# A change to a kernel

A Trainium2 kernel in Tile for eight cores. Each change is traced through the code before it is run; then its result is given, and at the end why.

## The inputs

From the reference program:

~~~python
kernel_name = 'mk_prb_d1_jaxref_r4_aa847f'
_drawn_inputs = setup_float32
def setup_float32(seed: int=0):
    np.random.seed(seed)
    _w = jnp.asarray
    def _L0_attn_setup():
        import jax, jax.numpy as jnp
        import numpy as np
        import math
        THETA = 500.0
        SCALE = 1.0
        NUM_HEADS = 16
        def apply_rope(t, theta=THETA, scale=SCALE):
            D = t.shape[-1]
            L = t.shape[-2]
            half = D // 2
            freqs = 1.0 / theta ** (jnp.arange(half, dtype=jnp.float32) / half)
            angles = scale * jnp.arange(L, dtype=jnp.float32)[:, None] * freqs[None, :]
            cos = jnp.cos(angles)
            sin = jnp.sin(angles)
            t1, t2 = (t[..., :half], t[..., half:])
            return jnp.concatenate([t1 * cos - t2 * sin, t1 * sin + t2 * cos], axis=-1)
        key = jax.random.key(0)
        k1, k2, k3 = jax.random.split(key, 3)
        B, L, Dm = (2, 1024, 256)
        x = jax.random.normal(k1, (B, L, Dm), dtype=jnp.float32)
        w_qkv = jax.random.normal(k2, (Dm, 3 * Dm), dtype=jnp.float32) * (1.0 / math.sqrt(Dm))
        b_qkv = jnp.zeros((3 * Dm,), dtype=jnp.float32)
        w_out = jax.random.normal(k3, (Dm, Dm), dtype=jnp.float32) * (1.0 / math.sqrt(Dm))
        b_out = jnp.zeros((Dm,), dtype=jnp.float32)
        return {'x': x, 'w_qkv': w_qkv, 'b_qkv': b_qkv, 'w_out': w_out, 'b_out': b_out}
    _L0_attn_in = _L0_attn_setup()
    def _L0_ffn_setup():
        import jax, jax.numpy as jnp
        import numpy as np
        B, S, D, T = (4, 1024, 256, 8)
        key = jax.random.key(0)
        k1, k2, k3, k4 = jax.random.split(key, 4)
        x = jax.random.normal(k1, (B, S, D), dtype=jnp.float32)
        tile_sigs = jax.random.normal(k2, (T, D), dtype=jnp.float32)
        bound = 1.0 / np.sqrt(D)
        W = jax.random.uniform(k3, (T, D, D), minval=-bound, maxval=bound, dtype=jnp.float32)
        b = jax.random.uniform(k4, (T, D), minval=-bound, maxval=bound, dtype=jnp.float32)
        return {'x': x, 'tile_sigs': tile_sigs, 'W': W, 'b': b}
    _L0_ffn_in = _L0_ffn_setup()
    _d = {'L0_attn_x': _L0_attn_in['x'], 'L0_attn_w_qkv': _L0_attn_in['w_qkv'], 'L0_attn_b_qkv': _L0_attn_in['b_qkv'], 'L0_attn_w_out': _L0_attn_in['w_out'], 'L0_attn_b_out': _L0_attn_in['b_out'], 'L0_ffn_tile_sigs': _L0_ffn_in['tile_sigs'], 'L0_ffn_W': _L0_ffn_in['W'], 'L0_ffn_b': _L0_ffn_in['b']}
    _x0 = _d['L0_attn_x']
    _d['L0_attn_x'] = jax.random.normal(jax.random.fold_in(jax.random.key(0), 1), (2, 2048, 256), dtype=_x0.dtype)
    del _x0
    return _d
def setup_float32(seed=0):
    import zlib
    import numpy as np
    out = dict(_drawn_inputs(seed))
    spreads = {'L0_attn_b_qkv': (0.0, 0.1), 'L0_attn_b_out': (0.0, 0.1)}
    factors = {}
    for name, (base, spread) in spreads.items():
        noise = np.random.default_rng([zlib.crc32(name.encode()), seed]).standard_normal(out[name].shape)
        drawn = base * np.exp(spread * noise) if base else spread * noise
        out[name] = jnp.asarray(drawn.astype(out[name].dtype))
    for name, factor in factors.items():
        out[name] = (out[name] * factor).astype(out[name].dtype)
    return out
def setup_inputs():
    return {k: jnp.asarray(v).astype(jnp.bfloat16) for k, v in setup_float32(0).items()}
~~~

## The kernel

This version passes the check below.

~~~python
import numpy as np
import ml_dtypes
from contextlib import ExitStack
import concourse.bass as bass
import concourse.tile as tile
from concourse import mybir
from concourse.replica_groups import get_cc_xor_peer_info
dt = mybir.dt
A = mybir.AluOpType
AF = mybir.ActivationFunctionType
BF = dt.bfloat16
F32 = dt.float32
PSUM = bass.MemoryType.PSUM
ET = mybir.EngineType
L = 2048
D = 256
H = 16
NCH = 4
QB = 256
SAFE = 57600.0
BLK = ((0, 256), (256, 128), (384, 128))
NB = len(BLK)
def input_shard_spec():
    return {"L0_attn_x": ("core_a", None, None)}
def _rope_table():
    half = 8
    freqs = (1.0 / np.float32(500.0) ** (np.arange(half, dtype=np.float32) / np.float32(half))).astype(np.float32)
    ang = (np.arange(L, dtype=np.float32)[:, None] * freqs[None, :]).astype(np.float32)
    cos, sin = np.cos(ang), np.sin(ang)
    i = np.arange(128) % 8
    blk = (np.arange(128) % 32) // 8
    tab = np.empty((NCH, 128, 512), np.float32)
    for g in range(NCH):
        tok = np.concatenate([g * 512 + 4 * np.arange(128) + j for j in range(4)])
        c, s = cos[tok].T[i], sin[tok].T[i]
        b = blk[:, None]
        tab[g] = np.where(b < 2, c, np.where(b == 2, s, -s))
    return tab.astype(ml_dtypes.bfloat16)
def _rope_sum():
    m = np.zeros((128, 128), np.float32)
    for s in range(4):
        for i in range(8):
            for ob, ibs in ((0, (0, 3)), (1, (1, 2)), (2, (1, 2)), (3, (0, 3))):
                for ib in ibs:
                    m[32 * s + 8 * ib + i, 32 * s + 8 * ob + i] = 1.0
    return m.astype(ml_dtypes.bfloat16)
def kernel(tc, ins, outs):
    nc = tc.nc
    x = ins["L0_attn_x"][0]
    wqkv = ins["L0_attn_w_qkv"]
    bqkv = ins["L0_attn_b_qkv"]
    wout = ins["L0_attn_w_out"]
    bout = ins["L0_attn_b_out"]
    sigs = ins["L0_ffn_tile_sigs"]
    W = ins["L0_ffn_W"]
    fb = ins["L0_ffn_b"]
    out = outs[0]
    tk_d = nc.inline_tensor(_rope_table(), name="ropetab")
    cm = np.zeros((128, 416), np.float32)
    cm[:, 0:128] = np.eye(128)
    cm = cm.astype(ml_dtypes.bfloat16)
    even = (np.arange(128) // 32) % 2 == 0
    cm[:, 128:256] = _rope_sum() * even
    cm[:, 256:384] = _rope_sum() * ~even
    cm[:, 384:416] = (np.arange(128)[:, None] // 32) == (np.arange(32)[None, :] % 4)
    cm_d = nc.inline_tensor(cm, name="cmats")
    im = np.zeros((128, 16), np.float32)
    im[:, 0:8] = np.arange(8)
    im[:, 8] = np.arange(128) % 32 >= 16
    im[:, 10] = 1e-5
    for h in range(4):
        im[:, 12 + h] = np.arange(128) // 32 == h
    iota_d = nc.inline_tensor(im, name="iota8")
    with ExitStack() as es:
        cp = es.enter_context(tc.tile_pool(name="const", bufs=1))
        wk = es.enter_context(tc.tile_pool(name="work", bufs=2))
        pp = es.enter_context(tc.tile_pool(name="pbuf", bufs=7))
        ps = es.enter_context(tc.tile_pool(name="ps", bufs=2, space=PSUM))
        pa = es.enter_context(tc.tile_pool(name="pa", bufs=2, space=PSUM))
        pacc = es.enter_context(tc.tile_pool(name="pacc", bufs=1, space=PSUM))
        def aux(shape=(128, 512), dtype=F32):
            return pa.tile(list(shape), dtype, name="aux", tag="aux")
        es.enter_context(tc.manual_schedule(engines={ET.PE, ET.DVE, ET.Pool, ET.Activation}))
        pid = nc.sync.partition_id()
        xs = [cp.tile([128, 4, D], BF, name=f"xs{g}") for g in range(NCH)]
        tk = [cp.tile([128, 512], BF, name=f"tk{g}") for g in range(NCH)]
        chunk = [(pid + g) % 4 for g in range(NCH)]
        def load_x(g):
            nc.sync.dma_start(out=xs[g][:], in_=x[bass.ds(chunk[g] * 512, 512), :].rearrange("(p j) d -> p j d", j=4))
        def load_tk(g):
            nc.sync.dma_start(out=tk[g][:], in_=tk_d[bass.ds(chunk[g], 1), :, :][0])
        cmt = cp.tile([128, 416], BF, name="cmt")
        ident = cmt[:, 0:128]
        rsum = [cmt[:, 128:256], cmt[:, 256:384]]
        bones = cmt[:, 384:416]
        wq_s = cp.tile([128, 2, 768], BF, name="wq_s")
        bq1 = cp.tile([1, 768], BF, name="bq1")
        im_s = cp.tile([128, 16], F32, name="im_s")
        iota = im_s[:, 0:8]
        for hx in range(2):
            nc.sync.dma_start(out=xs[0][:, 2 * hx:2 * hx + 2],
                              in_=x[bass.ds(chunk[0] * 512, 512), :].rearrange("(p j) d -> p j d", j=4)[:, 2 * hx:2 * hx + 2])
        nc.scalar.dma_start(out=wq_s[:, :, 0:512], in_=wqkv[:, 0:512].rearrange("(c p) n -> p c n", p=128))
        nc.scalar.dma_start(out=bq1[:], in_=bqkv[:].unsqueeze(0))
        nc.scalar.dma_start(out=im_s[:], in_=iota_d[:, :])
        nc.scalar.dma_start(out=cmt[:], in_=cm_d[:, :])
        load_tk(0)
        nc.sync.dma_start(out=wq_s[:, :, 512:768], in_=wqkv[:, 512:768].rearrange("(c p) n -> p c n", p=128))
        warm = cp.tile([128, 512], BF, name="warm")
        nc.vector.memset(warm[:], 1.0)
        ones = cp.tile([128, 128], BF, name="ones_s")
        nc.vector.memset(ones[:], 1.0)
        mhalf = cp.tile([128, 4], F32, name="mhalf")
        nc.gpsimd.memset(mhalf[:], -0.5)
        for g in range(1, NCH):
            load_x(g)
            load_tk(g)
        sg_s = cp.tile([8, D], BF, name="sg_s")
        nc.sync.dma_start(out=sg_s[:], in_=sigs[:, :])
        wo = cp.tile([128, 2, D], BF, name="wo")
        nc.sync.dma_start(out=wo[:], in_=wout[:, :].rearrange("(c p) n -> p c n", p=128))
        w2 = cp.tile([128, 2, 8, D], BF, name="w2")
        for c in range(2):
            nc.sync.dma_start(out=w2[:, c], in_=W[:, c * 128:(c + 1) * 128, :].rearrange("t p e -> p t e"))
        fb9 = cp.tile([128, D], BF, name="fb9")
        ohx = cp.tile([128, 4, 128], BF, name="ohx")
        ohT = cp.tile([128, 4, 128], BF, name="ohT")
        bo1 = cp.tile([1, D], BF, name="bo1")
        vt = [cp.tile([128, 4, H, 32], BF, name=f"vt{g}") for g in range(NCH)]
        kT = [cp.tile([128, 4, 512], BF, name=f"kT{g}") for g in range(NCH)]
        qzu = [cp.tile([128, 4, 512], BF, name=f"qz{u}") for u in range(2)]
        xnT = [cp.tile([128, 2, 512], BF, name=f"xnT{g}") for g in range(NCH)]
        mv0 = cp.tile([128, 4, 2], F32, name="mv0")
        bcol = cp.tile([128, 8], F32, name="bcol")
        wE = cp.tile([128, 2, 2, H, 2, 16], BF, name="wE")
        bE = cp.tile([1, 2, H, 2, 16], BF, name="bE")
        def dup_view(t, off):
            return t[:, off:off + 256].rearrange("p (h i) -> p h i", h=H).unsqueeze(2).to_broadcast([t.shape[0], H, 2, 16])
        for w in range(2):
            nc.gpsimd.tensor_copy(bE[:, w], dup_view(bq1, 256 * w))
        wEf = wE[:].rearrange("p c w h a i -> p c w (h a i)")
        bEf = bE[:].rearrange("p w h a i -> p w (h a i)")
        xnb = [cp.tile([128, 4, D], BF, name=f"xnb{g}") for g in range(NCH)]
        def ln_stats(g, js, mv):
            st = wk.tile([128, 4, 6], F32, name="st")
            for j in js:
                nc.vector.bn_stats(st[:, j], xs[g][:, j])
            for j in js:
                nc.vector.bn_aggr(mv[:, j], st[:, j])
        def ln_pool(g, js, mv):
            a, b = js[0], js[-1] + 1
            n = b - a
            ve = wk.tile([128, 4], F32, name="ve")
            nc.gpsimd.tensor_scalar(ve[:, 0:n], mv[:, a:b, 1], 1.0, 1e-5, A.mult, A.add)
            rstd = wk.tile([128, 4], F32, name="rstd")
            nc.gpsimd.tensor_tensor(rstd[:, 0:n], ve[:, 0:n], mhalf[:, 0:n], A.pow)
            nm = wk.tile([128, 4], F32, name="nm")
            nc.gpsimd.tensor_tensor(nm[:, 0:n], mv[:, a:b, 0], rstd[:, 0:n], A.mult)
            nc.gpsimd.tensor_scalar(nm[:, 0:n], nm[:, 0:n], -1.0, 0.0, A.mult, A.add)
            for i, j in enumerate(js):
                nc.gpsimd.tensor_scalar(xnb[g][:, j], xs[g][:, j], rstd[:, i:i + 1], nm[:, i:i + 1], A.mult, A.add)
        mvg = {g: cp.tile([128, 4, 2], F32, name=f"mvg{g}") for g in range(1, NCH)}
        def ln_steps(g):
            out = [lambda j=j: ln_stats(g, (j,), mvg[g]) for j in range(4)]
            out.append(lambda: (ln_pool(g, range(4), mvg[g]), vones(g)))
            return out
        def transp(dst, src, js):
            n = len(js)
            tp = aux((128, 2, n, 128), BF)
            for c in range(2):
                for i, j in enumerate(js):
                    nc.tensor.transpose(tp[:, c, i], src[:, j, c * 128:(c + 1) * 128], ident)
            nc.vector.tensor_copy(dst[:, :, js[0] * 128:(js[-1] + 1) * 128], tp[:].rearrange("p c j t -> p c (j t)"))
        def proj_k(g, c, t0=0, t1=512):
            kp = aux((128, t1 - t0))
            for dc in range(2):
                nc.tensor.matmul(kp[:], wEf[:, dc, 1, 128 * c:128 * (c + 1)], xnT[g][:, dc, t0:t1], start=dc == 0, stop=dc == 1)
            nc.vector.scalar_tensor_tensor(kT[g][:, c, t0:t1], kp[:], bcol[:, 4 + c:5 + c], tk[g][:, t0:t1], A.add, A.mult)
        qub = {}
        def proj_q(c, b):
            t0, t1 = b * QB, (b + 1) * QB
            qp = aux((128, QB))
            for dc in range(2):
                nc.tensor.matmul(qp[:], wEf[:, dc, 0, 128 * c:128 * (c + 1)], xnT[0][:, dc, t0:t1], start=dc == 0, stop=dc == 1)
            qub[c, b] = cp.tile([128, QB], BF, name=f"qu{c}_{b}")
            nc.vector.scalar_tensor_tensor(qub[c, b][:], qp[:], bcol[:, c:c + 1], tk[0][:, t0:t1], A.add, A.mult)
        def rope_q(c, b, fast=False):
            t0, t1 = b * QB, (b + 1) * QB
            q2 = aux((128, 2, QB))
            for u in range(2):
                nc.tensor.matmul(q2[:, u], rsum[u], qub[c, b][:], start=True, stop=True)
            if fast:
                nc.vector.tensor_copy(qzu[0][:, c, t0:t1], q2[:, 0])
                nc.scalar.copy(qzu[1][:, c, t0:t1], q2[:, 1])
            else:
                for u in range(2):
                    nc.vector.tensor_copy(qzu[u][:, c, t0:t1], q2[:, u])
        def proj_v(g, jp):
            vp = aux((128, 2, 256))
            for jj in range(2):
                j = 2 * jp + jj
                for dc in range(2):
                    nc.tensor.matmul(vp[:, jj], xnT[g][:, dc, j * 128:(j + 1) * 128], wq_s[:, dc, 512:768], start=dc == 0, stop=dc == 1)
            nc.vector.tensor_copy(vt[g][:, 2 * jp:2 * jp + 2, :, 0:16], vp[:].rearrange("p j (h i) -> p j h i", h=H))
        def vones(g):
            nc.gpsimd.memset(vt[g][:, :, :, 16:32], 1.0)
        def bias_cols():
            bp = aux((128, 8))
            for w in range(2):
                for c in range(4):
                    nc.tensor.matmul(bp[:, 4 * w + c:4 * w + c + 1], bEf[:, w, 128 * c:128 * (c + 1)], ones[0:1, 0:1], start=True, stop=True)
            return bp
        base = cp.tile([128, 4, D], F32, name="base")
        oh = cp.tile([128, 4, 8], F32, name="oh")
        sT = cp.tile([128, 2, 8], BF, name="sT")
        xT = cp.tile([128, 2, 512], BF, name="xT")
        nmean = cp.tile([128, 4], F32, name="nmean")
        ssum = cp.tile([128, 8], F32, name="ssum")
        sgn = cp.tile([8, D], BF, name="sgn")
        sgl = cp.tile([8, D], BF, name="sgl")
        def ffn_init():
            nc.gpsimd.memset(fb9[:], 0.0)
            nc.gpsimd.memset(ohx[:], 0.0)
            nc.gpsimd.memset(ohx[:, :, 0:1], 1.0)
            nc.sync.dma_start(out=fb9[1:9, :], in_=fb[:, :])
            nc.sync.dma_start(out=bo1[:], in_=bout[:].unsqueeze(0))
            nc.vector.tensor_scalar(sgn[:], sg_s[:], 0.0, None, A.is_gt)
            nc.vector.tensor_scalar(sgl[:], sg_s[:], 0.0, None, A.is_lt)
            nc.vector.tensor_tensor(sgn[:], sgn[:], sgl[:], A.subtract)
        def ffn_sign():
            sp = aux((128, 2, 8), BF)
            for c in range(2):
                nc.tensor.transpose(sp[:, c], sgn[:, c * 128:(c + 1) * 128], ident[0:8, 0:8])
            nc.vector.tensor_copy(sT[:], sp[:])
        scr = cp.tile([128, 4, 8], F32, name="scr")
        m8 = cp.tile([128, 4, 8], F32, name="m8")
        i8 = cp.tile([128, 4, 8], dt.uint32, name="i8")
        fi = cp.tile([128, 4], F32, name="fi")
        def route_a():
            rp = aux((128, 5, 8))
            for c in range(2):
                nc.tensor.matmul(rp[:, 4], ones[:], sT[:, c], start=c == 0, stop=c == 1)
            for j in range(4):
                for c in range(2):
                    nc.tensor.matmul(rp[:, j], xT[:, c, j * 128:(j + 1) * 128], sT[:, c], start=c == 0, stop=c == 1)
            nc.vector.tensor_copy(ssum[:], rp[:, 4])
            nc.vector.tensor_scalar(nmean[:], mv0[:, :, 0], -1.0, None, A.mult)
            for j in range(4):
                nc.vector.scalar_tensor_tensor(scr[:, j], ssum[:], nmean[:, j:j + 1], rp[:, j], A.mult, A.add)
        def route_b():
            for j in range(4):
                nc.vector.max_with_indices(m8[:, j], i8[:, j], scr[:, j])
        def route_c():
            nc.vector.tensor_copy(fi[:], i8[:, :, 0])
            for j in range(4):
                nc.vector.tensor_scalar(oh[:, j], iota, fi[:, j:j + 1], None, A.is_equal)
            nc.vector.tensor_copy(ohx[:, :, 1:9], oh[:])
        def ffn_oht():
            op = aux((128, 4, 128), BF)
            for j in range(4):
                nc.tensor.transpose(op[:, j], ohx[:, j], ident)
            nc.vector.tensor_copy(ohT[:], op[:])
        def ffn_part(j, q):
            yp = aux((128, 2, 256))
            for dc in range(2):
                nc.tensor.matmul(yp[:], xnT[0][:, dc, j * 128:(j + 1) * 128], w2[:, dc, 2 * q:2 * q + 2], start=dc == 0, stop=dc == 1)
            for u in range(2):
                t = 2 * q + u
                prev = xs[0][:, j] if t == 0 else base[:, j]
                nc.vector.scalar_tensor_tensor(base[:, j], yp[:, u], oh[:, j, t:t + 1], prev, A.mult, A.add)
        bvc = cp.tile([128, 2], BF, name="bvc")
        def out_bias_a():
            bvp = aux((128, 2))
            for c in range(2):
                nc.tensor.matmul(bvp[:, c:c + 1], bq1[:, 512 + 128 * c:640 + 128 * c], ones[0:1, 0:1], start=True, stop=True)
            nc.vector.tensor_copy(bvc[:], bvp[:])
        def out_bias_b():
            bop = aux((1, 256))
            for c in range(2):
                nc.tensor.matmul(bop[:], bvc[:, c:c + 1], wo[:, c], start=c == 0, stop=c == 1)
            nc.vector.tensor_tensor(fb9[0:1, :], bop[:], bo1[:], A.add)
        def tiles_of(qn, jp):
            return (2 * jp, 2 * jp + 1) if qn == 256 else (0, 1, 2, 3)
        def attn_unit(b, g, c, jp, sp):
            q0, qn = BLK[b]
            sc = ps.tile([128, 1024], F32, name="slot", tag="slot")
            for t, j in enumerate(tiles_of(qn, jp)):
                for r in range(2):
                    nc.tensor.matmul(
                        sc[:, r * 512 + t * qn:r * 512 + (t + 1) * qn],
                        kT[g][64 * r:64 * r + 64, c, j * 128:(j + 1) * 128],
                        qzu[sp][64 * r:64 * r + 64, c, q0:q0 + qn],
                        start=True, stop=True, tile_position=(64 * r, 0))
            p = pp.tile([128, 1024], BF, name="pexp")
            nc.scalar.activation(p[:], sc[:], AF.Exp, scale=0.25)
            return p
        def attn_pv(acc, p2, b, g, c, jp):
            qn = BLK[b][1]
            for t, j in enumerate(tiles_of(qn, jp)):
                for s in range(4):
                    u = s // 2
                    nc.tensor.matmul(
                        acc[32 * s:32 * s + 32, c * qn:(c + 1) * qn],
                        vt[g][:, j, 4 * c + s],
                        p2[s % 2][:, u * 512 + t * qn:u * 512 + (t + 1) * qn],
                        start=(g == 0 and j == 0 and c * qn % 512 == 0),
                        stop=(g == NCH - 1 and j == 3),
                        tile_position=(0, 32 * s), skip_group_check=True)
        oN = {}
        aSb = {}
        def grab(acc, b, c):
            qn = BLK[b][1]
            aSb[b, c] = cp.tile([128, qn], BF, name=f"aS{b}_{c}")
            nc.vector.tensor_copy(aSb[b, c][:], acc[:, c * qn:(c + 1) * qn])
        def norm_c(b, *cs):
            nh = BLK[b][1] // 128
            n = len(cs)
            tp = aux((128, n, nh, 128), BF)
            for i, c in enumerate(cs):
                for h in range(nh):
                    nc.tensor.transpose(tp[:, i, h], aSb[b, c][:, h * 128:(h + 1) * 128], ident)
            rl = wk.tile([128, n, nh, 4], F32, name="rl")
            if cs[0] == 0:
                oN[b] = cp.tile([128, nh, 4, 4, 16], BF, name=f"oN{b}")
            tv = tp[:].rearrange("p n h (s e) -> p (n h s) e", s=4)
            rv_ = rl[:].rearrange("p n h s -> p (n h s)")
            nc.vector.reciprocal(rv_, tv[:, :, 16])
            for i, c in enumerate(cs):
                nc.vector.tensor_tensor(oN[b][:, :, c], tp[:, i].rearrange("p h (s e) -> p h s e", s=4)[:, :, :, 0:16],
                                        rl[:, i].unsqueeze(3).to_broadcast([128, nh, 4, 16]), A.mult)
        oT = {}
        def back_t(b, *ccs):
            nh = BLK[b][1] // 128
            n = len(ccs)
            tp = aux((128, n, nh, 128), BF)
            for i, cc in enumerate(ccs):
                for h in range(nh):
                    nc.tensor.transpose(tp[:, i, h], oN[b][:, h, 2 * cc:2 * cc + 2].rearrange("p c s i -> p (c s i)"), ident)
            if ccs[0] == 0:
                oT[b] = cp.tile([128, 2, nh, 128], BF, name=f"oT{b}")
            nc.vector.tensor_tensor(oT[b][:, ccs[0]:ccs[-1] + 1], tp[:], fbT[b][:, ccs[0]:ccs[-1] + 1], A.add)
        res = [cp.tile([128, qn // 128, D], BF, name=f"res{b}") for b, (q0, qn) in enumerate(BLK)]
        recv = [cp.tile([128, 8, qn // 128 * D], BF, name=f"recv{b}") for b, (q0, qn) in enumerate(BLK)]
        ov = out.rearrange("b l d -> (b l) d").rearrange("(r p j) d -> p r j d", r=8, j=4)
        opt = {}
        def out_pre(b, last=False):
            t0, nh = BLK[b][0] // 128, BLK[b][1] // 128
            if last:
                o2 = ps.tile([128, 1024], F32, name="slot", tag="slot")
                opt[b] = [o2[:, 0:256]]
            else:
                o2 = aux((128, nh, 256))
                opt[b] = [o2[:, t] for t in range(nh)]
            for t in range(nh):
                nc.tensor.matmul(opt[b][t], ohT[:, t0 + t], fb9[:], start=True, stop=False)
                nc.tensor.matmul(opt[b][t], oT[b][:, 0, t], wo[:, 0], start=False, stop=False)
                if not last:
                    nc.tensor.matmul(opt[b][t], oT[b][:, 1, t], wo[:, 1], start=False, stop=True)
        def out_fin(b, last=False):
            t0, nh = BLK[b][0] // 128, BLK[b][1] // 128
            if last:
                nc.tensor.matmul(opt[b][0], oT[b][:, 1, 0], wo[:, 1], start=False, stop=True)
            for t in range(nh):
                nc.vector.tensor_tensor(res[b][:, t], opt[b][t], base[:, t0 + t], A.add)
        fbT = [cp.tile([128, 2, qn // 128, 128], BF, name=f"fbT{b}") for b, (q0, qn) in enumerate(BLK)]
        sq = [cp.tile([128, 4, 512], BF, name=f"sq{g}") for g in range(NCH + 1)]
        nrm = cp.tile([128, NCH + 1], F32, name="nrm")
        kmx = cp.tile([128, 1], F32, name="kmx")
        okc = cp.tile([128, 1], BF, name="okc")
        cnt = cp.tile([1, 1], dt.int32, name="cnt")
        def square_k(g):
            for c in range(4):
                nc.gpsimd.tensor_tensor(sq[g][:, c], kT[g][:, c], kT[g][:, c], A.mult)
        def square_q(b):
            for c in range(4):
                nc.gpsimd.tensor_tensor(sq[NCH][:, c, b * QB:(b + 1) * QB], qub[c, b][:], qub[c, b][:], A.mult)
        def bound(i):
            bp = aux()
            for c in range(4):
                nc.tensor.matmul(bp[32 * c:32 * c + 32, :], bones, sq[i][:, c], start=True, stop=True,
                                 tile_position=(0, 32 * c), skip_group_check=True)
            nc.vector.reduce_max(nrm[:, i:i + 1], bp[:], axis=mybir.AxisListType.X)
        def bound_ok():
            nc.vector.reduce_max(kmx[:], nrm[:, 0:NCH], axis=mybir.AxisListType.X)
            nc.vector.tensor_scalar(okc[:], nrm[:, NCH:NCH + 1], kmx[:], SAFE, A.mult, A.is_le)
        def bound_count():
            fp = aux((1, 1))
            nc.tensor.matmul(fp[:], okc[:], ones[:, 0:1], start=True, stop=True)
            nc.vector.tensor_copy(cnt[:], fp[:])
        def true_max_path(live_p, live_acc):
            fbN = cp.tile([128, 4, 16, 16], BF, name="fbN")
            ks = cp.tile([128, 4, 512], BF, name="ks")
            vs = cp.tile([128, 16, 32], BF, name="vs")
            qs = cp.tile([128, 128], BF, name="qs")
            pT = cp.tile([128, 16, 128], BF, name="pT")
            m2 = cp.tile([128, 4], F32, name="m2")
            with tc.For_i(0, 4) as c:
                with tc.For_i(0, 4) as hs:
                    with tc.For_i(0, 4) as i:
                        for g in range(NCH):
                            nc.scalar.copy(ks[:, g], kT[g][:, bass.ds(c, 1), :][:, 0])
                            nc.vector.tensor_copy(vs[:, 4 * g:4 * g + 4], vt[g][:, :, bass.ds(c * 4 + hs, 1), :][:, :, 0])
                        nc.vector.tensor_tensor(qs[:], qzu[0][:, bass.ds(c, 1), bass.ds(i * 128, 128)][:, 0],
                                                qzu[1][:, bass.ds(c, 1), bass.ds(i * 128, 128)][:, 0], A.add)
                        nc.vector.tensor_scalar(qs[:], qs[:], im_s[:, bass.ds(hs + 12, 1)], None, A.mult)
                        sl = [ps.tile([128, 1024], F32, name="slot", tag="slot") for _ in range(2)]
                        for g in range(NCH):
                            nc.tensor.matmul(sl[g // 2][:, (g % 2) * 512:(g % 2 + 1) * 512], qs[:], ks[:, g], start=True, stop=True)
                        for k in range(2):
                            nc.vector.reduce_max(m2[:, k:k + 1], sl[k][:], axis=mybir.AxisListType.X)
                        nc.vector.reduce_max(m2[:, 2:3], m2[:, 0:2], axis=mybir.AxisListType.X)
                        nc.vector.tensor_scalar(m2[:, 3:4], m2[:, 2:3], -0.25, None, A.mult)
                        for k in range(2):
                            pe = wk.tile([128, 8, 128], BF, name="pe")
                            nc.scalar.activation(pe[:].rearrange("p k t -> p (k t)"), sl[k][:], AF.Exp, bias=m2[:, 3:4], scale=0.25)
                            tp = aux((128, 8, 128), BF)
                            for t in range(8):
                                nc.tensor.transpose(tp[:, t], pe[:, t], ident)
                            nc.vector.tensor_copy(pT[:, 8 * k:8 * k + 8], tp[:])
                        ov_ = aux((128, 32))
                        for t in range(16):
                            nc.tensor.matmul(ov_[:], pT[:, t], vs[:, t], start=t == 0, stop=t == 15)
                        rl = wk.tile([128, 1], F32, name="rlf")
                        nc.vector.reciprocal(rl[:], ov_[:, 16:17])
                        nc.vector.tensor_scalar(fbN[:, bass.ds(i, 1), bass.ds(c * 4 + hs, 1), :][:, 0, 0], ov_[:, 0:16], rl[:], None, A.mult)
            for b, (q0, qn) in enumerate(BLK):
                nh = qn // 128
                tp = aux((128, 2, nh, 128), BF)
                for cc in range(2):
                    for h in range(nh):
                        nc.tensor.transpose(tp[:, cc, h], fbN[:, q0 // 128 + h, 8 * cc:8 * cc + 8].rearrange("p a i -> p (a i)"), ident)
                nc.vector.tensor_copy(fbT[b][:], tp[:])
            for u in range(2):
                nc.vector.memset(qzu[u][:], 0.0)
            for c in range(4):
                nc.vector.tensor_scalar(aSb[0, c][:], warm[:, 0:256], im_s[:, 8:9], None, A.mult)
            for g in range(NCH):
                nc.vector.memset(vt[g][:, :, :, 0:16], 0.0)
            for p in live_p:
                nc.vector.memset(p[:], 1.0)
            nc.vector.tensor_scalar(live_acc, warm[:], im_s[:, 8:9], None, A.mult)
        def send(b):
            t0, nh = BLK[b][0] // 128, BLK[b][1] // 128
            with tc.collective(replica_groups=[list(range(8))], shared_outs=[recv[b][:]], sems=1, stream=f"s{b}") as cc:
                for arm in tc.SwitchCoreId([ET.Pool, ET.SP]):
                    rank = arm.logical % 8
                    node = arm.node_id_4
                    if rank:
                        peer = get_cc_xor_peer_info(arm.logical, rank, node_id_4=node)
                        cc.remote_dma(recv[b][:, rank], res[b][:].rearrange("p t d -> p (t d)"), remote_sem=cc.sems[0],
                                      pid=peer.peer_pid, routing_id=peer.peer_routing_id, dma_engine_mask=peer.peer_dma_mask)
                    else:
                        cc.wait_entry_barrier(synchronizes=[])
                        nc.sync.dma_start(out=ov[:, 0, t0:t0 + nh, :], in_=res[b][:])
                        tot = 0
                        for r in range(1, 8):
                            tot += bin(get_cc_xor_peer_info(arm.logical + r, r, node_id_4=node).peer_dma_mask).count("1")
                        cc.wait_inc(cc.sems[0], tot, acquire=[recv[b][:]])
                        nc.sync.dma_start(out=ov[:, 1:8, t0:t0 + nh, :],
                                          in_=recv[b][:, 1:8].rearrange("p r (t d) -> p r t d", t=nh))
        wslot = ps.tile([128, 1024], F32, name="slot", tag="slot")
        def warm_up(n):
            for _ in range(n):
                nc.tensor.matmul(wslot[:, 0:512], warm[:, 0:128], warm[:], start=True, stop=True)
        sd2 = wk.tile([128, 4], F32, name="sd2")
        nc.scalar.activation(sd2[:, 0:1], warm[:, 0:1], AF.Sqrt)
        warm_up(8)
        bcp = bias_cols()
        warm_up(4)
        for dc in range(2):
            nc.vector.tensor_copy(wE[:, dc, 0], dup_view(wq_s[:, dc], 0))
            nc.scalar.copy(wE[:, dc, 1], dup_view(wq_s[:, dc], 256))
        ln_stats(0, (0, 1), mv0)
        sd = wk.tile([128, 4], F32, name="sd")
        rs0 = wk.tile([128, 4], F32, name="rs0")
        nc.scalar.activation(sd[:, 0:2], mv0[:, 0:2, 1], AF.Sqrt, bias=im_s[:, 10:11])
        ln_stats(0, (2,), mv0)
        def scale0(js):
            for j in js:
                nc.vector.tensor_scalar(xnb[0][:, j], xs[0][:, j], mv0[:, j, 0:1], rs0[:, j:j + 1], A.subtract, A.mult)
        def norm0(js):
            nc.vector.reciprocal(rs0[:, js[0]:js[-1] + 1], sd[:, js[0]:js[-1] + 1])
            scale0(js)
        norm0((0, 1))
        nc.vector.tensor_copy(bcol[:], bcp[:])
        ln_stats(0, (3,), mv0)
        nc.scalar.activation(sd[:, 2:4], mv0[:, 2:4, 1], AF.Sqrt, bias=im_s[:, 10:11])
        nc.scalar.activation(sd2[:, 2:3], warm[:, 0:1], AF.Exp)
        transp(xnT[0], xnb[0], (0, 1))
        warm_up(2)
        nc.vector.reciprocal(rs0[:, 2:4], sd[:, 2:4])
        scale0((2,))
        proj_q(0, 0)
        proj_k(0, 0, 0, 256)
        warm_up(1)
        scale0((3,))
        rope_q(0, 0, True)
        transp(xnT[0], xnb[0], (2, 3))
        vones(0)
        doubles = [(b, g, c, jp) for b in range(NB) for g in range(NCH) for c in range(4) for jp in range(BLK[b][1] // 128)]
        pend = []
        acc = {}
        def acc_of(b):
            if b == 0:
                if 0 not in acc:
                    acc[0] = pacc.tile([128, 1024], F32, name="acc")
                return acc[0]
            if 1 not in acc:
                acc[1] = pacc.tile([128, 1024], F32, name="acc")
            return acc[1][:, 512 * (b - 1):512 * b]
        def retire(item):
            p2, dd = item
            b, g, c, jp = dd
            attn_pv(acc_of(b), p2, *dd)
            if g == NCH - 1 and tiles_of(BLK[b][1], jp)[-1] == 3:
                return lambda: grab(acc_of(b), b, c)
            return None
        units = [(n, sp) for n in range(len(doubles)) for sp in range(2)]
        sched = {}
        def at(u, *fs):
            sched.setdefault(u, []).extend(fs)
        bn = ln_steps(1)
        at(1, lambda: proj_k(0, 0, 256, 512), lambda: proj_q(1, 0))
        at(2, lambda: proj_k(0, 1, 0, 256), lambda: rope_q(1, 0))
        at(3, lambda: proj_v(0, 0))
        at(4, lambda: proj_k(0, 1, 256, 512))
        at(5, lambda: proj_q(2, 0), lambda: proj_v(0, 1))
        at(6, lambda: proj_k(0, 2), bn[0])
        at(7, lambda: rope_q(2, 0), bn[1])
        at(8, lambda: proj_q(3, 0), bn[2])
        at(9, lambda: proj_k(0, 3), bn[3], bn[4])
        at(10, lambda: rope_q(3, 0))
        for g, us in ((2, (12, 14, 16, 18, 18)), (3, (26, 28, 30, 32, 32))):
            for u, f in zip(us, ln_steps(g)):
                at(u, f)
        for g, us in ((1, (13, 14, 15, 21, 25, 17, 19)), (2, (23, 27, 33, 37, 41, 31, 35)), (3, (39, 43, 47, 51, 53, 45, 49))):
            at(us[0], lambda g=g: transp(xnT[g], xnb[g], range(4)))
            for c in range(4):
                at(us[1 + c], lambda g=g, c=c: proj_k(g, c))
            for jp in range(2):
                at(us[5 + jp], lambda g=g, jp=jp: proj_v(g, jp))
        at(20, ffn_init)
        at(29, lambda: transp(xT, xs[0], range(4)))
        at(32, ffn_sign)
        at(34, route_a)
        at(38, route_b)
        at(40, route_c)
        at(42, ffn_oht)
        at(55, lambda: proj_q(0, 1))
        for cn in range(4):
            at(57 + 2 * cn, lambda c=cn: rope_q(c, 1), (lambda c=cn: proj_q(c + 1, 1)) if cn < 3 else out_bias_a)
        at(64, out_bias_b)
        at(68, bound_count)
        def ffn_at(j, us):
            for q, u in enumerate(us):
                at(u, lambda q=q: ffn_part(j, q))
        ffn_at(0, (65, 67, 69, 75))
        at(77, lambda: norm_c(0, 0, 1))
        at(79, lambda: norm_c(0, 2, 3))
        at(81, lambda: back_t(0, 0, 1))
        ffn_at(1, (83, 85, 87, 89))
        at(91, lambda: out_pre(0))
        at(93, lambda: (out_fin(0), send(0)))
        ffn_at(2, (95, 97, 99, 101))
        at(103, lambda: norm_c(1, 0, 1))
        at(105, lambda: norm_c(1, 2, 3))
        at(107, lambda: back_t(1, 0, 1))
        at(109, lambda: out_pre(1))
        at(111, lambda: (out_fin(1), send(1)))
        ffn_at(3, (113, 115, 117, 119))
        at(125, lambda: norm_c(2, 0))
        at(127, lambda: norm_c(2, 1))
        at(19, lambda: square_k(0))
        at(33, lambda: square_k(1))
        at(42, lambda: square_k(2))
        at(43, lambda: square_q(0))
        at(54, lambda: square_k(3))
        at(61, lambda: square_q(1))
        at(36, lambda: bound(0))
        at(44, lambda: bound(1))
        at(54, lambda: bound(2))
        at(64, lambda: bound(3))
        at(66, lambda: bound(4), bound_ok)
        at(0, lambda: [nc.gpsimd.memset(t[:], 0.0) for t in fbT])
        def keep_warm():
            wp = aux()
            nc.tensor.matmul(wp[:], warm[:, 0:128], warm[:], start=True, stop=True)
        cur = None
        for un, (n, sp) in enumerate(units):
            dd = doubles[n]
            b, g, c, jp = dd
            p = attn_unit(b, g, c, jp, sp)
            fin = None
            if sp == 0:
                cur = p
                if len(pend) > 1:
                    fin = retire(pend.pop(0))
            else:
                pend.append(((cur, p), dd))
            if fin:
                fin()
            for f in sched.get(un, ()):
                f()
            if sp == 1 and un not in sched and un - 1 not in sched:
                keep_warm()
            if un == 73:
                rv = nc.values_load(cnt[0:1, 0:1], min_val=0, max_val=128)
                with tc.If(rv < 128, preferred_fallthrough_block=False):
                    true_max_path([t for pr, _ in pend for t in pr], acc_of(1))
        retire(pend.pop(0))()
        back_t(2, 0)
        out_pre(2, True)
        norm_c(2, 2)
        retire(pend.pop(0))()
        norm_c(2, 3)
        back_t(2, 1)
        out_fin(2, True)
        send(2)
~~~

## The check

Each version is built for the chip and then run in the instruction-level simulator with its race detector on. The run must end, and the outputs must be finite and agree with the reference within bounds. A version can fail by a data race, a semaphore race, a deadlock, NaN or inf, wrong values, a read of memory that it has not written, or a refusal by the build. The simulator fills memory that was never written with NaN and refuses most reads of bytes that still belong to an earlier tile. Tile gives a tile its slot at its first write; tiles of one tag take their slots in the order in which the code first writes them, while other ready work may be reordered; a deadlock over slots is found when the kernel is built. The race detector takes semaphore waits and drains, with what follows from them, as order. Queue order serves between TensorE's matmuls and transposes, except in the row-tile case below; on another engine it does not order a compute instruction's write after an earlier compute instruction's read, whatever the distance. It also counts as data races, when nothing orders them, two engines on one PSUM bank and 32-partition quadrant, reads included; two matmuls from different row tiles of one tiling mode into one bank and quadrant; and two Pool instructions in which different Q7 cores both read or both write the same 16 partitions, the cores being counted from each operand's start partition. A wait on an engine's compute instruction covers its earlier compute instructions. Most reads of SBUF or PSUM bytes last written under another tensor's name are refused, padding included.

## Change 1, to the kernel above

~~~diff
--- before.py
+++ after.py
@@ -74,7 +74,7 @@
     with ExitStack() as es:
         cp = es.enter_context(tc.tile_pool(name="const", bufs=1))
         wk = es.enter_context(tc.tile_pool(name="work", bufs=2))
-        pp = es.enter_context(tc.tile_pool(name="pbuf", bufs=7))
+        pp = es.enter_context(tc.tile_pool(name="pbuf", bufs=11))
         ps = es.enter_context(tc.tile_pool(name="ps", bufs=2, space=PSUM))
         pa = es.enter_context(tc.tile_pool(name="pa", bufs=2, space=PSUM))
         pacc = es.enter_context(tc.tile_pool(name="pacc", bufs=1, space=PSUM))
@@ -522,18 +522,18 @@
         bn = ln_steps(1)
         at(1, lambda: proj_k(0, 0, 256, 512), lambda: proj_q(1, 0))
         at(2, lambda: proj_k(0, 1, 0, 256), lambda: rope_q(1, 0))
-        at(3, lambda: proj_v(0, 0))
-        at(4, lambda: proj_k(0, 1, 256, 512))
-        at(5, lambda: proj_q(2, 0), lambda: proj_v(0, 1))
-        at(6, lambda: proj_k(0, 2), bn[0])
-        at(7, lambda: rope_q(2, 0), bn[1])
-        at(8, lambda: proj_q(3, 0), bn[2])
-        at(9, lambda: proj_k(0, 3), bn[3], bn[4])
-        at(10, lambda: rope_q(3, 0))
+        at(3, lambda: proj_k(0, 1, 256, 512))
+        at(4, lambda: proj_q(2, 0))
+        at(5, lambda: proj_k(0, 2))
+        at(6, lambda: rope_q(2, 0), bn[0])
+        at(7, lambda: proj_q(3, 0), lambda: proj_v(0, 0), bn[1])
+        at(9, lambda: proj_k(0, 3), bn[2])
+        at(10, lambda: rope_q(3, 0), bn[3], bn[4])
+        at(11, lambda: proj_v(0, 1))
         for g, us in ((2, (12, 14, 16, 18, 18)), (3, (26, 28, 30, 32, 32))):
             for u, f in zip(us, ln_steps(g)):
                 at(u, f)
-        for g, us in ((1, (13, 14, 15, 21, 25, 17, 19)), (2, (23, 27, 33, 37, 41, 31, 35)), (3, (39, 43, 47, 51, 53, 45, 49))):
+        for g, us in ((1, (13, 15, 17, 21, 25, 18, 19)), (2, (23, 27, 33, 37, 41, 31, 35)), (3, (39, 43, 47, 51, 53, 45, 49))):
             at(us[0], lambda g=g: transp(xnT[g], xnb[g], range(4)))
             for c in range(4):
                 at(us[1 + c], lambda g=g, c=c: proj_k(g, c))
@@ -593,15 +593,17 @@
             fin = None
             if sp == 0:
                 cur = p
-                if len(pend) > 1:
+                if len(pend) > (3 if un < 71 else 1):
                     fin = retire(pend.pop(0))
             else:
                 pend.append(((cur, p), dd))
+                if un in (71, 73):
+                    fin = retire(pend.pop(0))
             if fin:
                 fin()
             for f in sched.get(un, ()):
                 f()
-            if sp == 1 and un not in sched and un - 1 not in sched:
+            if sp == 1 and un not in sched and un - 1 not in sched and un not in (71, 73):
                 keep_warm()
             if un == 73:
                 rv = nc.values_load(cnt[0:1, 0:1], min_val=0, max_val=128)
~~~

### Trace

1. The hunks, in order.
 - `bufs=7` becomes `bufs=11` for pool `pbuf`, whose only tag is `pexp`: [128, 1024] BF, 2048 bytes per partition, so 8 KiB more.
 - In the schedule, `proj_v(0, 0)` moves from unit 3 to 7 and `proj_v(0, 1)` from 5 to 11. The g = 0 `proj_k`, `proj_q` and `rope_q` calls and the `bn` steps are re-spaced.
 - For g = 1, `proj_k` for c = 0 and 1 moves to units 15 and 17, and `proj_v` jp = 0 moves from 17 to 18.
 - The retire threshold becomes 3 while `un < 71`. Extra retires stand at units 71 and 73, and `keep_warm` skips those units. This touches `pend`, the `acc` banks and `vt`.

2. Is there space for 11 `pexp` buffers? Rounded bytes per partition:
 - x, tables, weights and small constants: about 31.9 K
 - `vt` and `kT`: 32.8 K
 - `qzu` and `xnT`: 16.4 K
 - `wE`, `bE`, `xnb`, `base`, `xT` and small tiles: about 22 K
 - `qub` and `aSb`: 8.2 K
 - `oN`, `oT`, `res` and `fbT`: 8.2 K
 - `recv`: 16.4 K
 - `sq`: 20.5 K
 - true-max tiles: 11.5 K
 - `pbuf`: 22.5 K
 - work pool: about 5 K

 The total is near 196,000 bytes. The Trainium skill's SBUF page leaves about 208 KiB (212,992 bytes) usable, so the sum fits with well over 5 KiB to spare.

3. Can the `pexp` slots deadlock? At an even unit 2n, `pend` holds four pairs (8 tiles), and `attn_unit` adds a ninth before the retire. The tile of unit 11 takes the slot of unit 0's tile, which belongs to pair 0 and is retired at unit 8. In the PE order that retire stands ahead of the scores of unit 11. A middle trip: unit 40 reuses the slot of unit 29 (pair 14), retired at unit 36. The releases come first each time, so there is no cycle.

4. How does the queue run at the start?
 - Pairs are appended at units 1, 3, 5 and 7.
 - At unit 8 the length is 4, and `len(pend) > (3 if un < 71 else 1)` holds, so pair 0 is retired and 3 remain.
 - Unit 9 appends pair 4.
 - At unit 10 the length is 4 again, and pair 1 is retired.
 - In general, unit 2n retires pair n - 4.

5. How does it run around the `If`?
 - Unit 70 retires pair 31, the last of block 0, and its `grab` fills `aSb[0, 3]`.
 - Unit 71 appends pair 35 and retires 32. Unit 72 has length 3 and retires 33. Unit 73 appends 36 and retires 34, which leaves 35 and 36.
 - Unit 74 retires 35 and unit 76 retires 36, as under the old rule of n - 2.

 At the `If`, `live_p` therefore holds four tiles, as before. All four `aSb[0, c]` exist, and `acc_of(1)` has been written by pairs 32 to 34.

6. Is the accumulator hand-over sound? `pacc` has one buffer. `acc[1]` is first written at unit 71, after the grab of c = 3 issued at unit 70, and Tile makes the matmul wait for that read. Pair 32 (g = 0, c = 0) carries `start` at j = 0, and pairs 33 to 35 find their bits clear at j = 0 and overwrite. The two extra retires have g = 0, so their `fin` is None and the overwritten `fin` loses nothing.

7. Do the scores find `kT` and `qzu`? Jobs of unit u are issued after the scores of unit u.

| Scores of unit | Reads | Written at unit |
|---|---|---|
| 2 | `kT[0]` c0, 256:512 | 1 |
| 4 | c1, first half; `rope_q(1, 0)` | 2 |
| 6 | c1, second half | 3 |
| 8 | c2; its rope | 5; 6 |
| 12 | c3; its rope | 9; 10 |
| 16 | `kT[1]` c0 | 15 |
| 20 | `kT[1]` c1 | 17 |
| 24 | `kT[1]` c2 | 21 |
| 28 | `kT[1]` c3 | 25 |

 `proj_q(2, 0)` at 4 and `proj_q(3, 0)` at 7 precede their ropes at 6 and 10. `bn[4]` at 10 precedes the transpose at 13. Every row is written in time.

8. Does `attn_pv` find `vt`? Pair 0 is (0, 0, 0, 0). Its retire at unit 8 reads `vt[0][:, 0..1, 0..3]`. `proj_v(0, 0)` wrote columns 0:16 of j = 0 and 1 at unit 7, and `vones(0)` wrote columns 16:32 before the loop. That one is in order.

9. And pair 1? The list has jp innermost, so `doubles[1]` is (0, 0, 0, 1), and `tiles_of(256, 1)` gives (2, 3). By step 4 it is retired at unit 10. Inside unit 10 the order is `attn_unit`, `retire(pend.pop(0))`, then the jobs of unit 10: `rope_q(3, 0), bn[3], bn[4]`. The matmul reads `vt[g][:, j, 4 * c + s]`, a [128, 32] operand, for j = 2 and 3.

10. Who has written those bytes by then? Columns 16:32 come from `vones(0)`. Columns 0:16 of j = 2 and 3 come only from `proj_v(0, 1)`, whose copy goes to `vt[g][:, 2 * jp:2 * jp + 2, :, 0:16]` with jp = 1. The diff places it with `at(11, lambda: proj_v(0, 1))`, one unit after the read. The `memset(vt[g][:, :, :, 0:16], 0.0)` in `true_max_path` is later still, at unit 73.

11. Could reordering put the write first? Tile derives dependencies from the code order. With the read traced first, the copy of unit 11 is a write after a read and waits for the matmul. PE is also under `manual_schedule`, and its stream has the pair 1 matmuls ahead of the `proj_v(0, 1)` matmuls. So the read meets unwritten bytes on every schedule. `vt0` is a `const` tile with a name of its own, and no earlier tile is shown to own its bytes, so they are never-written memory that the simulator fills with NaN.

12. What follows from it? The stationary operand holds NaN in its first 16 columns, which go to accumulator rows 32s to 32s + 15. All four heads of c = 0 are hit, and the NaN would stay in `acc[0]` up to the grab at unit 58.

13. The remaining `vt` places: pair 2 at unit 12 needs j = 0, 1, and pair 3 at unit 14 needs j = 2, 3, which unit 11 has written by then. For g = 1, pair 8 is retired at unit 24 and pair 9 at 26, after `proj_v` at 18 and 19 and `vones(1)` at unit 10. For g = 2, pair 16 at unit 40 follows units 31 and 35. For g = 3, pair 24 at 56 follows 45 and 49. Only pair 1 is early.

14. Weighing: space, slots, the accumulator hand-over and the queue around the `If` close. The one fault is certain: the retire of pair 1 at unit 10 reads `vt[0]` token tiles 2 and 3 before `proj_v(0, 1)` at unit 11. The forecast is a failure by a read of never-written memory. NaN on the way would be the same fault's next sign, ranked second because the read comes first.

Verdict before the run: it reads memory that it has not written, or goes out of bounds (chance of passing: 3 in 100).

### Result

The version read memory that it had not written, or went out of bounds.

~~~text
concourse.bass_interp.WorkerFailure: Worker process crashed during simulation: 1 (exit code 1), 2 (exit code 1), 3 (exit code 1), 4 (exit code 1), 5 (exit code 1), 6 (exit code 1), 7 (exit code 1), 8 (exit code 1)
Worker 1 raised RuntimeError: Attempt to read data for sbuf tensor vt0_159 (id: 28) accessed memory that's partially uninitialized
(The other workers' errors are in this exception's `raised`, and on stderr.)
~~~

## Trying a fix

Step 10 found this fault. The `vt0_159` of the message is `vt[0]`, and its uninitialized part is columns 0:16 of j = 2 and 3. The repair puts `proj_v(0, 1)` before the retire at unit 10; unit 8 holds no other job.

~~~diff
--- before.py
+++ after.py
@@ -530,5 +530,5 @@
         at(9, lambda: proj_k(0, 3), bn[2])
         at(10, lambda: rope_q(3, 0), bn[3], bn[4])
-        at(11, lambda: proj_v(0, 1))
+        at(8, lambda: proj_v(0, 1))
         for g, us in ((2, (12, 14, 16, 18, 18)), (3, (26, 28, 30, 32, 32))):
             for u, f in zip(us, ln_steps(g)):
~~~

At unit 8 the projection writes token tiles 2 and 3 two units before pair 1 is retired, and `xnT[0]` is complete before the loop. The `aux` tile is only taken earlier and is released by its own copy, so no slot cycle arises. Unit 11 gains no `keep_warm`, because unit 10 is scheduled. The other `vt`, `kT` and `qzu` places close. What remains is a fault hidden behind the crash, perhaps around the `If`, which looks unlikely. Chance of passing: 93 in 100.

The patched version passed the check.

The pass confirms that the read now follows its writer; the patched version was not run on a chip. The patch cures the fault and adds no excess order. It gives up only part of one move: `proj_v(0, 1)` goes from unit 5 to 8, not to 11. Unit 9 would also precede the retire at unit 10. The run tested the other hunks only together.

## Why change 1 failed

The rule, from the check: a matmul's read of SBUF bytes that nothing has written is refused. A partly written operand does not escape it. Before the change pair 1 was retired at unit 6, after `proj_v(0, 1)` at unit 5.

A chip would be harmed too (not run): the code traces the read ahead of its writers, so head group c = 0 would accumulate whatever SBUF held.

The trace in hindsight. Steps 9 and 10 decided it, and both hold. Step 11 rests partly on how Tile treats a read traced before its writer; the refused read bears it out. The NaN of step 12 was not reached, since the read itself was refused. A deadlock over slots is found when the kernel is built, and change 1 stopped only in the simulation, so its own run already shows that the 11 buffers fit and that their slots do not deadlock. The patched version keeps `bufs=11` and passes too.

To carry over. When a software pipeline's retire threshold or the unit of a producer changes, list for the items concerned, the first few above all, the unit at which each is retired, and check it against the unit that writes every token tile it reads, counting that the retire runs before the jobs of its own unit.
